# A change to a kernel

A Trainium2 kernel in Tile for eight cores. Each change is traced through the code before it is run; then its result is given, and at the end why.

## The inputs

From the reference program:

~~~python
kernel_name = 'mk_conv_seq_d1_conv_nchw256_86b073'
~~~

The reference program's inputs, by name, type and shape, before any split over the cores:

~~~text
x: bfloat16 [32, 256, 56, 56]
L0_conv_w1: bfloat16 [128, 128, 3, 3]
L0_conv_w2: bfloat16 [128, 128, 3, 3]
L0_conv_bn1_gamma: bfloat16 [128]
L0_conv_bn1_beta: bfloat16 [128]
L0_conv_bn1_mean: bfloat16 [128]
L0_conv_bn1_var: bfloat16 [128]
L0_conv_bn2_gamma: bfloat16 [128]
L0_conv_bn2_beta: bfloat16 [128]
L0_conv_bn2_mean: bfloat16 [128]
L0_conv_bn2_var: bfloat16 [128]
L0_conv_move0_bias: bfloat16 [128]
L0_conv_move1_bias: bfloat16 [128]
~~~

## The kernel

This version passes the check below.

~~~python
from concourse import mybir, bass
from concourse.libnrt import PhysicalAddress, logical_to_physical_core_id
from concourse.kernels.custom_comms.operand import get_peer_info
from concourse.masks import make_identity
BF = mybir.dt.bfloat16
F32 = mybir.dt.float32
OP = mybir.AluOpType
ACTF = mybir.ActivationFunctionType
EPS = 1e-5
NI = 4
HW = 56 * 56
CH = HW // 2
NCHUNK = 6 + 3 * NI
SLOTS = 4
ROWS = 7
G = 56 // ROWS
N = ROWS * 56
def input_shard_spec():
    return {}
def addr(arm, lg):
    return PhysicalAddress.from_phys(
        logical_to_physical_core_id(lg, arm.node_id_4), node_id=arm.node_id_4
    )
def kernel(tc, ins, outs):
    nc = tc.nc
    out = outs[0]
    x = ins["x"]
    ov = out.rearrange("(s k) (j f) h w -> k f j s (h w)", k=NI, f=4)
    pid = nc.sync.partition_id()
    root = pid == 0
    with (
        tc.sbuf_pool(name="const", bufs=1) as cst,
        tc.sbuf_pool(name="data", bufs=1) as dat,
        tc.sbuf_pool(name="work", bufs=3) as wk,
        tc.sbuf_pool(name="landp", bufs=SLOTS) as lp,
        tc.psum_pool(name="ps", bufs=5) as pp,
        tc.psum_pool(name="pss", bufs=1) as pss,
    ):
        A = [dat.tile([128, HW], BF, name=f"a{k}") for k in range(NI)]
        X2 = [[dat.tile([128, CH], BF, name=f"x2{k}{h}") for h in range(2)] for k in range(NI)]
        PU = [[dat.tile([128, CH], BF, name=f"pu{k}{h}") for h in range(2)] for k in range(NI // 2)]
        BA = [dat.tile([128, 58, 58], BF, name=f"ba{k}") for k in range(2)]
        BX = [dat.tile([128, 58, 58], BF, name=f"bx{k}") for k in range(2)]
        FA = dat.tile([128, HW], BF, name="fa")
        FX = dat.tile([128, CH], BF, name="fx")
        ident = cst.tile([128, 128], BF, name="ident")
        make_identity(nc, ident[:])
        prm = cst.tile([8, 128], BF, name="prm")
        prb = cst.tile([2, 128], BF, name="prb")
        pub = cst.tile([128, 2], BF, name="pub")
        w1r = cst.tile([128, 1152], BF, name="w1r")
        w2r = cst.tile([128, 1152], BF, name="w2r")
        xf = x.rearrange("b c h w -> b c (h w)")
        worker, feeder = pid != 0, pid == 1
        apid = nc.scalar.partition_id()
        gfeeder = nc.gpsimd.partition_id() == 1
        def own(k, lo, hi, p=pid):
            return xf[bass.ds(p * NI + k, 1), lo:hi, :].rearrange("o c f -> (o c) f")
        def half(h):
            return slice(CH * h, CH * h + CH)
        def load_pu(i, h, q=nc.sync, p=pid):
            for b in range(2):
                q.dma_start(
                    out=PU[i][h][64 * b : 64 * b + 64, :], in_=own(2 * i + b, 192, 256, p)[:, half(h)]
                )
        def load_x2(k, q=nc.sync, p=pid, **kw):
            for h in range(2):
                q.dma_start(out=X2[k][h][64:128, :], in_=own(k, 128, 192, p)[:, half(h)], **kw)
        def vec(n):
            return ins["L0_conv_" + n].rearrange("(o c) -> o c", o=1)
        bu0 = ins["L0_conv_move0_bias"].rearrange("(c o) -> c o", o=1)[64:128]
        bo1 = ins["L0_conv_move1_bias"].rearrange("(c t) -> c t", t=2)[:, 1:2]
        w2v = ins["L0_conv_w2"].rearrange("(j t) i h w -> t j (i h w)", t=2)
        def bias_pu(i, h):
            p = PU[i][h][:]
            nc.vector.tensor_scalar(p, p, pubf[:, 0:1], pubf[:, 1:2], OP.add, OP.add)
        def bias_x2(k):
            for h in range(2):
                p = X2[k][h][64:128, :]
                nc.vector.tensor_scalar(p, p, b0x, None, OP.add)
        def border(t):
            nc.vector.memset(t[:, 0:1, :], 0.0)
            nc.vector.memset(t[:, 57:58, :], 0.0)
            nc.vector.memset(t[:, 1:57, 0:1], 0.0)
            nc.vector.memset(t[:, 1:57, 57:58], 0.0)
        pubf = cst.tile([128, 2], F32, name="pubf")
        def weights(wr, permute, nm):
            wb = cst.tile([128, 9, 128], BF, name="wb")
            wT = cst.tile([128, 9, 128], BF, name=f"wT{nm}")
            if permute:
                o = wb[:].rearrange("p k (t j) -> p k t j", t=2)
                i = wr[:].rearrange("p (j t k) -> p k t j", t=2, k=9)
                for k in range(9):
                    nc.vector.tensor_scalar(o[:, k], i[:, k], 0.0, 0.5, OP.is_ge, OP.subtract)
            else:
                i = wr[:].rearrange("p (c k) -> p k c", k=9)
                nc.vector.tensor_scalar(wb[:], i, 0.0, 0.5, OP.is_ge, OP.subtract)
            pt = pss.tile([128, 2, 8, 128], BF, name="pt")
            ptf = pt[:].rearrange("p a b c -> p (a b) c")
            for k in range(9):
                nc.tensor.transpose(ptf[:, k], wb[:, k], ident[:])
            nc.vector.tensor_copy(wT[:, 0:5], ptf[:, 0:5])
            nc.scalar.copy(wT[:, 5:9], ptf[:, 5:9])
            return wT
        def binarize(dst, src, r0, r1):
            nc.vector.tensor_scalar(
                dst[:, 1 + r0 : 1 + r1, 1:57],
                src.rearrange("p (h w) -> p h w", w=56),
                0.0, 0.5, OP.is_ge, OP.subtract,
            )
        def binarize_a(k, h):
            binarize(BA[k % 2], A[k][:, half(h)], 28 * h, 28 * h + 28)
        b0x = b1e = s1 = c1 = s2 = c2 = hi1 = lo1 = w1T = w2T = None
        def conv(wT, src, g):
            ps = pp.tile([128, ROWS, 56], F32, name="ps")
            for k in range(9):
                dy, dx = divmod(k, 3)
                nc.tensor.matmul(
                    ps[:], lhsT=wT[:, k], rhs=src[:, ROWS * g + dy : ROWS * g + dy + ROWS, dx : dx + 56],
                    start=(k == 0), stop=(k == 8),
                )
            return ps
        gp = nc.gpsimd
        SYNC = mybir.DependencyInfo(mybir.DependencyClass.Sync, mybir.DependencyReason.DATA)
        def route(src, dst):
            i = get_peer_info(src, dst)
            return i.peer_pid, i.peer_routing_id, i.peer_dma_mask
        def arms():
            for arm in gp.switch_core_id(n=256):
                r = arm.logical % 8
                yield arm, r, [addr(arm, arm.logical - r + q) for q in range(8)]
        def signal(sem, local, arm, to, release):
            p, rid, mask = route(arm.pa, to)
            gp.remote_sem_update(sem, local, p, rid, mask & -mask, release=release)
        def transfer(dst, src, sem, local, arm, to):
            p, rid, mask = route(arm.pa, to)
            gp.remote_dma(dst, src, sem, local, p, rid, mask)
            return mask.bit_count()
        def top_up(sem, n):
            if n:
                gp.sem_inc(sem, n)
        slots = []
        ends = []
        def credit():
            i = len(slots)
            land = lp.tile([128, 7, CH], BF, name="land")
            cr = tc.alloc_semaphore(f"credit{i}")
            told = tc.alloc_semaphore(f"told{i}")
            slots.append((land, cr))
            ends.append((told, 7))
            now = tc.alloc_semaphore(f"now{i}")
            with tc.tile_critical(name=f"credit{i}", done={(now, 1): [land[:]]}):
                gp.clobber_nop([gp.lower_ap(land[:])])
                gp.sem_inc(now, 1)
                for arm, r, peers in arms():
                    if r == 0:
                        for q in range(1, 8):
                            signal(cr, told, arm, peers[q], [land[:]])
                    else:
                        top_up(told, 7)
        stores = []
        def store(land, parts):
            done = []
            for dst, src in parts:
                d = nc.sync.dma_start(out=dst, in_=src, cond=root)
                if len(stores) >= 2:
                    for e in stores[-2]:
                        tc.add_manual_dep(d.ins, e.ins.name, SYNC)
                done.append(d)
            stores.append(done)
        sent = [0]
        def send(tile, pieces, parts, credits=0):
            i = sent[0]
            sent[0] += 1
            while len(slots) < credits:
                credit()
            if i == len(slots):
                slots.append((lp.tile([128, 7, CH], BF, name="land"), None))
            land, cr = slots[i]
            got = tc.alloc_semaphore(f"got{i}")
            out_ = tc.alloc_semaphore(f"out{i}")
            n = len(pieces)
            ends.append((out_, 16 * n))
            issued = tc.alloc_semaphore(f"issued{i}")
            with tc.tile_critical(
                name=f"send{i}", done={(issued, 1): [land[:], tile[:]]}
            ):
                gp.clobber_nop([gp.lower_ap(land[:])])
                gp.keepalive_nop([gp.lower_ap(src) for _, _, src in pieces])
                for arm, r, peers in arms():
                    if r:
                        if cr is not None:
                            gp.wait_ge(cr, 1)
                        m = 0
                        for p0, p1, src in pieces:
                            w = src.shape[-1]
                            m += transfer(land[p0:p1, r - 1, 0:w], src, got, out_, arm, peers[0])
                        top_up(out_, 16 * n - m)
                        top_up(got, 80 * n)
                    else:
                        top_up(out_, 16 * n)
                gp.sem_inc(issued, 1)
            seen = tc.alloc_semaphore(f"seen{i}")
            with tc.tile_critical(name=f"arrived{i}", done={(seen, 1): [land[:]]}):
                nc.sync.clobber_nop([nc.sync.lower_ap(land[:])])
                nc.sync.wait_ge(got, 80 * n)
                nc.sync.sem_inc(seen, 1)
            store(land, parts(land))
        fsem = {}
        def feed(k):
            got, out_, done = (tc.alloc_semaphore(f"f{n}{k}") for n in ("got", "out", "issued"))
            fsem[k] = got, out_
            parts = [(A[k][:], FA[:])]
            parts += [(X2[k][h][64:128, :], FX[64 * h : 64 * h + 64, :]) for h in range(2)]
            with tc.tile_critical(
                name=f"feed{k}", done={(done, 1): [A[k][:], X2[k][0][:], X2[k][1][:], FA[:], FX[:]]}
            ):
                gp.clobber_nop([gp.lower_ap(d) for d, _ in parts])
                gp.keepalive_nop([gp.lower_ap(d) for _, d in parts])
                for arm, r, peers in arms():
                    if r == 1:
                        assert 48 == sum(transfer(d, f, got, out_, arm, peers[0]) for d, f in parts)
                    else:
                        top_up(out_, 48)
                    if r:
                        top_up(got, 48)
                gp.sem_inc(done, 1)
        def fed(k):
            seen = tc.alloc_semaphore(f"fed{k}")
            with tc.tile_critical(
                name=f"fed{k}", done={(seen, 1): [A[k][:], X2[k][0][:], X2[k][1][:]]}
            ):
                gp.clobber_nop([gp.lower_ap(t) for t in (A[k][:], X2[k][0][64:128, :], X2[k][1][64:128, :])])
                gp.wait_ge(fsem[k][0], 48)
                gp.sem_inc(seen, 1)
        def stage(k, q=nc.gpsimd):
            if k > 1:
                free = tc.alloc_semaphore(f"free{k}")
                with tc.tile_critical(name=f"free{k}", done={(free, 1): [FA[:], FX[:]]}):
                    gp.clobber_nop([gp.lower_ap(t[:]) for t in (FA, FX)])
                    gp.wait_ge(fsem[k - 1][1], 48)
                    gp.sem_inc(free, 1)
            c = feeder if q is nc.sync else gfeeder
            q.dma_start(out=FA[:], in_=xf[k, 0:128, :], cond=c)
            for h in range(2):
                q.dma_start(out=FX[64 * h : 64 * h + 64, :], in_=xf[k, 128:192, half(h)], cond=c)
        def load(k):
            nc.sync.dma_start(out=A[k][:], in_=own(k, 0, 128), cond=worker)
            load_x2(k, cond=worker)
        def st(dst, src):
            nc.sync.dma_start(out=dst, in_=src, cond=root)
        def send_p(i, h, c0, c1_, credits=0):
            cs = slice(CH * h + c0, CH * h + c1_)
            def parts(land):
                return [
                    (ov[2 * i + b, 3][:, 1:, cs], land[64 * b : 64 * b + 64, :, 0 : c1_ - c0])
                    for b in range(2)
                ]
            send(PU[i][h], [(0, 128, PU[i][h][:, c0:c1_])], parts, credits)
        def own_p(i, h):
            for b in range(2):
                st(ov[2 * i + b, 3][:, 0, half(h)], PU[i][h][64 * b : 64 * b + 64, :])
        def send_q(k, credits):
            def parts(land):
                return [(ov[k, 1][:, 1:, half(h)], land[64 * h : 64 * h + 64]) for h in range(2)]
            a = A[k]
            send(a, [(64 * h, 64 * h + 64, a[64:128, half(h)]) for h in range(2)], parts, credits)
            st(ov[k, 1][:, 0, :], a[64:128, :])
        def send_r(k, h, credits):
            x2 = X2[k][h]
            def parts(land):
                return [(ov[k, 2 * q][:, 1:, half(h)], land[64 * q : 64 * q + 64]) for q in range(2)]
            send(x2, [(0, 128, x2[:])], parts, credits)
            for q in range(2):
                st(ov[k, 2 * q][:, 0, half(h)], x2[64 * q : 64 * q + 64, :])
        def evict(ps, s, c):
            t = wk.tile([128, N], F32, name="t")
            nc.scalar.activation(
                t[:], ps[:].rearrange("p h w -> p (h w)"), ACTF.Identity, bias=c[:], scale=s[:]
            )
            return t
        def conv1(k, mid=None):
            a, bx = A[k], BX[k % 2]
            for g in range(G):
                cs = slice(N * g, N * g + N)
                x2 = X2[k][g // (G // 2)][:, N * (g % (G // 2)) : N * (g % (G // 2)) + N]
                t = evict(conv(w1T, BA[k % 2], g), s1, c1)
                nc.vector.tensor_tensor(a[:, cs], t[:], a[:, cs], OP.add)
                nc.vector.tensor_scalar(x2[0:64], a[0:64, cs], 1.0, -1.0, OP.min, OP.max)
                nc.vector.tensor_scalar(
                    a[64:128, cs], a[64:128, cs], hi1[64:128], lo1[64:128], OP.min, OP.max
                )
                binarize(bx, x2, ROWS * g, ROWS * g + ROWS)
                if g == G // 2 and mid:
                    mid()
        def conv2(k, credits, mid=None):
            bx = BX[k % 2]
            for g in range(G):
                x2 = X2[k][g // (G // 2)][:, N * (g % (G // 2)) : N * (g % (G // 2)) + N]
                t = evict(conv(w2T, bx, g), s2, c2)
                nc.vector.tensor_tensor(x2, t[:], x2, OP.add)
                nc.vector.tensor_scalar(x2, x2, 1.0, -1.0, OP.min, OP.max)
                if g == G // 2 - 1:
                    send_r(k, 0, credits[0])
                if g == G // 2 and mid:
                    mid()
            send_r(k, 1, credits[1])
        def prepare(k):
            for h in range(2):
                binarize_a(k, h)
            bias_x2(k)
        with tc.manual_schedule():
            load_pu(0, 0)
            for h, q in enumerate((nc.scalar, nc.gpsimd)):
                q.dma_start(out=pub[64 * h : 64 * h + 64, 0:1], in_=bu0)
                q.dma_start(out=pub[64 * h : 64 * h + 64, 1:2], in_=bo1)
            nc.sync.dma_start(
                out=w1r[:], in_=ins["L0_conv_w1"].rearrange("o i h w -> o (i h w)")
            )
            for h in range(2):
                nc.sync.dma_start(out=A[0][:, half(h)], in_=own(0, 0, 128)[:, half(h)])
            for i, n in enumerate(["move0_bias", "move1_bias"]):
                nc.scalar.dma_start(out=prb[i : i + 1, :], in_=vec(n))
            for m, base in ((1, 0), (2, 4)):
                for i, n in enumerate(["gamma", "beta", "mean", "var"]):
                    nc.gpsimd.dma_start(out=prm[base + i : base + i + 1, :], in_=vec(f"bn{m}_{n}"))
            load_pu(0, 1)
            load_x2(0, nc.scalar, apid)
            for t in range(2):
                nc.scalar.dma_start(out=w2r[64 * t : 64 * t + 64, :], in_=w2v[t])
            load_pu(1, 0)
            border(BA[0])
            nc.vector.tensor_copy(pubf[:], pub[:])
            bias_pu(0, 0)
            w1T = weights(w1r, False, "1")
            for h in range(2):
                binarize_a(0, h)
            own_p(0, 0)
            send_p(0, 0, 0, 392)
            load_pu(1, 1)
            send_p(0, 0, 392, 784)
            bias_pu(0, 1)
            stage(1, nc.sync)
            load(1)
            send_p(0, 0, 784, CH)
            load(2)
            send_p(0, 1, 0, CH)
            own_p(0, 1)
            load(3)
            pq = pss.tile([128, 6, 16], F32, name="pq")
            pr2 = prm[:].rearrange("r (j t) -> r t j", t=2)
            prb2 = prb[:].rearrange("r (j t) -> r t j", t=2)
            def columns(q, c0, rows, lo, hi):
                nc.tensor.matmul(
                    pq[0:64, q, c0 : c0 + rows], lhsT=lo, rhs=ident[0:rows, 0:rows], start=True, stop=True
                )
                nc.tensor.matmul(
                    pq[64:128, q, c0 : c0 + rows], lhsT=hi, rhs=ident[0:rows, 0:rows], start=True, stop=True
                )
            bl, bu, be, bo = prb[:, 0:64], prb[:, 64:128], prb2[:, 0], prb2[:, 1]
            for q, h in enumerate((bu, bo, bl, be)):
                columns(q, 0, 2, h, h)
            bv = cst.tile([128, 4, 2], F32, name="bv")
            nc.vector.tensor_copy(bv[:], pq[:, 0:4, 0:2])
            b0x, b1e = bv[64:128, 2, 0:1], bv[64:128, 3, 1:2]
            pq2 = pss.tile([128, 6, 16], F32, name="pq")
            pq = pq2
            columns(4, 0, 8, prm[:, 0:64], prm[:, 64:128])
            columns(5, 0, 8, pr2[:, 0], pr2[:, 1])
            pv = cst.tile([128, 2, 8], F32, name="pv")
            nc.vector.tensor_copy(pv[:], pq[:, 4:6, 0:8])
            sd = cst.tile([128, 2], F32, name="sd")
            for q in range(2):
                nc.vector.tensor_scalar(sd[:, q : q + 1], pv[:, q, 4 * q + 3 : 4 * q + 4], EPS, None, OP.add)
            nc.scalar.activation(sd[:], sd[:], ACTF.Sqrt)
            nc.vector.reciprocal(sd[:], sd[:])
            def bn_vectors(q, nm):
                inv = cst.tile([128, 1], F32, name=f"inv{nm}")
                s = cst.tile([128, 1], F32, name=f"s{nm}")
                c = cst.tile([128, 1], F32, name=f"c{nm}")
                gamma, beta, mean = (pv[:, q, 4 * q + i : 4 * q + i + 1] for i in range(3))
                nc.vector.tensor_tensor(inv[:], gamma, sd[:, q : q + 1], OP.mult)
                nc.vector.tensor_scalar(s[:], inv[:], 4.0, None, OP.mult)
                nc.vector.tensor_tensor(c[:], mean, inv[:], OP.mult)
                nc.vector.tensor_tensor(c[:], beta, c[:], OP.subtract)
                return s, c
            s1, c1 = bn_vectors(0, "1")
            s2, c2 = bn_vectors(1, "2")
            hi1 = cst.tile([128, 1], F32, name="hi1")
            lo1 = cst.tile([128, 1], F32, name="lo1")
            nc.vector.memset(hi1[0:64], 1.0)
            nc.vector.memset(lo1[0:64], -1.0)
            nc.vector.tensor_scalar(hi1[64:128], b1e, 1.0, None, OP.add)
            nc.vector.tensor_scalar(lo1[64:128], b1e, -1.0, None, OP.add)
            nc.vector.tensor_tensor(c1[64:128], c1[64:128], b1e, OP.add)
            border(BX[0])
            bias_x2(0)
            bias_pu(1, 0)
            bias_pu(1, 1)
            send_p(1, 0, 0, CH, 5)
            own_p(1, 0)
            feed(1)
            send_p(1, 1, 0, CH, 6)
            own_p(1, 1)
            border(BA[1])
            border(BX[1])
            fed(1)
            stage(2)
            conv1(0)
            w2T = weights(w2r, True, "2")
            send_q(0, 8)
            feed(2)
            conv2(0, (9, 10), lambda: prepare(1))
            fed(2)
            stage(3)
            conv1(1, lambda: prepare(2))
            send_q(1, 11)
            feed(3)
            conv1(2)
            send_q(2, 12)
            fed(3)
            conv2(1, (13, 14), lambda: prepare(3))
            conv1(3)
            send_q(3, 16)
            conv2(2, (17, 18))
            conv2(3, (18, 18))
            fin = tc.alloc_semaphore("fin")
            with tc.tile_critical(name="fin", done={(fin, 1): [FA[:], FX[:]]}):
                gp.keepalive_nop([gp.lower_ap(FA[:]), gp.lower_ap(FX[:])])
                for sem, n in ends + [(fsem[k][1], 48) for k in fsem]:
                    gp.wait_ge(sem, n)
                gp.sem_inc(fin, 1)
~~~

## The check

Each version is built for the chip and then run in the instruction-level simulator with its race detector on. The run must end, and the outputs must be finite and agree with the reference within bounds. A version can fail by a data race, a semaphore race, a deadlock, NaN or inf, wrong values, a read of memory that it has not written, or a refusal by the build. The simulator fills memory that was never written with NaN and refuses most reads of bytes that still belong to an earlier tile. Tile gives a tile its slot at its first write; tiles of one tag take their slots in the order in which the code first writes them, while other ready work may be reordered; a deadlock over slots is found when the kernel is built.

## Change 1, to the kernel above

~~~diff
--- before.py
+++ after.py
@@ -10,7 +10,7 @@
 NI = 4
 HW = 56 * 56
 CH = HW // 2
-NCHUNK = 6 + 3 * NI
+NCHUNK = 7 + 3 * NI
 SLOTS = 4
 ROWS = 7
 G = 56 // ROWS
@@ -74,31 +74,32 @@
         def bias_pu(i, h):
             p = PU[i][h][:]
             nc.vector.tensor_scalar(p, p, pubf[:, 0:1], pubf[:, 1:2], OP.add, OP.add)
-        def bias_x2(k):
-            for h in range(2):
-                p = X2[k][h][64:128, :]
-                nc.vector.tensor_scalar(p, p, b0x, None, OP.add)
+        def bias_x2(k, h):
+            p = X2[k][h][64:128, :]
+            nc.vector.tensor_scalar(p, p, b0x, None, OP.add)
         def border(t):
             nc.vector.memset(t[:, 0:1, :], 0.0)
             nc.vector.memset(t[:, 57:58, :], 0.0)
             nc.vector.memset(t[:, 1:57, 0:1], 0.0)
             nc.vector.memset(t[:, 1:57, 57:58], 0.0)
         pubf = cst.tile([128, 2], F32, name="pubf")
-        def weights(wr, permute, nm):
+        def signs1():
             wb = cst.tile([128, 9, 128], BF, name="wb")
-            wT = cst.tile([128, 9, 128], BF, name=f"wT{nm}")
-            if permute:
-                o = wb[:].rearrange("p k (t j) -> p k t j", t=2)
-                i = wr[:].rearrange("p (j t k) -> p k t j", t=2, k=9)
-                for k in range(9):
-                    nc.vector.tensor_scalar(o[:, k], i[:, k], 0.0, 0.5, OP.is_ge, OP.subtract)
-            else:
-                i = wr[:].rearrange("p (c k) -> p k c", k=9)
-                nc.vector.tensor_scalar(wb[:], i, 0.0, 0.5, OP.is_ge, OP.subtract)
+            i = w1r[:].rearrange("p (c k) -> p k c", k=9)
+            nc.vector.tensor_scalar(wb[:], i, 0.0, 0.5, OP.is_ge, OP.subtract)
+            return wb
+        def signs2(wb, k):
+            o = wb[:].rearrange("p k (t j) -> p k t j", t=2)
+            i = w2r[:].rearrange("p (j t k) -> p k t j", t=2, k=9)
+            nc.vector.tensor_scalar(o[:, k], i[:, k], 0.0, 0.5, OP.is_ge, OP.subtract)
+        def turn(wb):
             pt = pss.tile([128, 2, 8, 128], BF, name="pt")
             ptf = pt[:].rearrange("p a b c -> p (a b) c")
             for k in range(9):
                 nc.tensor.transpose(ptf[:, k], wb[:, k], ident[:])
+            return ptf
+        def copy_out(ptf, nm):
+            wT = cst.tile([128, 9, 128], BF, name=f"wT{nm}")
             nc.vector.tensor_copy(wT[:, 0:5], ptf[:, 0:5])
             nc.scalar.copy(wT[:, 5:9], ptf[:, 5:9])
             return wT
@@ -140,15 +141,16 @@
             if n:
                 gp.sem_inc(sem, n)
         slots = []
-        ends = []
+        told, outs_, now, issued, seen = (
+            tc.alloc_semaphore(n) for n in ("told", "out", "now", "issued", "seen")
+        )
+        ends = {told: 0, outs_: 0}
         def credit():
             i = len(slots)
             land = lp.tile([128, 7, CH], BF, name="land")
             cr = tc.alloc_semaphore(f"credit{i}")
-            told = tc.alloc_semaphore(f"told{i}")
             slots.append((land, cr))
-            ends.append((told, 7))
-            now = tc.alloc_semaphore(f"now{i}")
+            ends[told] += 7
             with tc.tile_critical(name=f"credit{i}", done={(now, 1): [land[:]]}):
                 gp.clobber_nop([gp.lower_ap(land[:])])
                 gp.sem_inc(now, 1)
@@ -178,10 +180,9 @@
                 slots.append((lp.tile([128, 7, CH], BF, name="land"), None))
             land, cr = slots[i]
             got = tc.alloc_semaphore(f"got{i}")
-            out_ = tc.alloc_semaphore(f"out{i}")
+            out_ = outs_
             n = len(pieces)
-            ends.append((out_, 16 * n))
-            issued = tc.alloc_semaphore(f"issued{i}")
+            ends[out_] += 16 * n
             with tc.tile_critical(
                 name=f"send{i}", done={(issued, 1): [land[:], tile[:]]}
             ):
@@ -200,7 +201,6 @@
                     else:
                         top_up(out_, 16 * n)
                 gp.sem_inc(issued, 1)
-            seen = tc.alloc_semaphore(f"seen{i}")
             with tc.tile_critical(name=f"arrived{i}", done={(seen, 1): [land[:]]}):
                 nc.sync.clobber_nop([nc.sync.lower_ap(land[:])])
                 nc.sync.wait_ge(got, 80 * n)
@@ -226,13 +226,13 @@
                         top_up(got, 48)
                 gp.sem_inc(done, 1)
         def fed(k):
-            seen = tc.alloc_semaphore(f"fed{k}")
+            met = tc.alloc_semaphore(f"fed{k}")
             with tc.tile_critical(
-                name=f"fed{k}", done={(seen, 1): [A[k][:], X2[k][0][:], X2[k][1][:]]}
+                name=f"fed{k}", done={(met, 1): [A[k][:], X2[k][0][:], X2[k][1][:]]}
             ):
                 gp.clobber_nop([gp.lower_ap(t) for t in (A[k][:], X2[k][0][64:128, :], X2[k][1][64:128, :])])
                 gp.wait_ge(fsem[k][0], 48)
-                gp.sem_inc(seen, 1)
+                gp.sem_inc(met, 1)
         def stage(k, q=nc.gpsimd):
             if k > 1:
                 free = tc.alloc_semaphore(f"free{k}")
@@ -279,21 +279,22 @@
                 t[:], ps[:].rearrange("p h w -> p (h w)"), ACTF.Identity, bias=c[:], scale=s[:]
             )
             return t
-        def conv1(k, mid=None):
+        def conv1(k, hook=None, ready=()):
             a, bx = A[k], BX[k % 2]
+            ready = list(ready)
             for g in range(G):
                 cs = slice(N * g, N * g + N)
                 x2 = X2[k][g // (G // 2)][:, N * (g % (G // 2)) : N * (g % (G // 2)) + N]
-                t = evict(conv(w1T, BA[k % 2], g), s1, c1)
+                t = evict(ready.pop(0) if ready else conv(w1T, BA[k % 2], g), s1, c1)
                 nc.vector.tensor_tensor(a[:, cs], t[:], a[:, cs], OP.add)
                 nc.vector.tensor_scalar(x2[0:64], a[0:64, cs], 1.0, -1.0, OP.min, OP.max)
                 nc.vector.tensor_scalar(
                     a[64:128, cs], a[64:128, cs], hi1[64:128], lo1[64:128], OP.min, OP.max
                 )
                 binarize(bx, x2, ROWS * g, ROWS * g + ROWS)
-                if g == G // 2 and mid:
-                    mid()
-        def conv2(k, credits, mid=None):
+                if hook:
+                    hook(g)
+        def conv2(k, credits, hook=None):
             bx = BX[k % 2]
             for g in range(G):
                 x2 = X2[k][g // (G // 2)][:, N * (g % (G // 2)) : N * (g % (G // 2)) + N]
@@ -302,13 +303,9 @@
                 nc.vector.tensor_scalar(x2, x2, 1.0, -1.0, OP.min, OP.max)
                 if g == G // 2 - 1:
                     send_r(k, 0, credits[0])
-                if g == G // 2 and mid:
-                    mid()
+                if hook:
+                    hook(g)
             send_r(k, 1, credits[1])
-        def prepare(k):
-            for h in range(2):
-                binarize_a(k, h)
-            bias_x2(k)
         with tc.manual_schedule():
             load_pu(0, 0)
             for h, q in enumerate((nc.scalar, nc.gpsimd)):
@@ -324,17 +321,18 @@
             for m, base in ((1, 0), (2, 4)):
                 for i, n in enumerate(["gamma", "beta", "mean", "var"]):
                     nc.gpsimd.dma_start(out=prm[base + i : base + i + 1, :], in_=vec(f"bn{m}_{n}"))
-            load_pu(0, 1)
-            load_x2(0, nc.scalar, apid)
-            for t in range(2):
-                nc.scalar.dma_start(out=w2r[64 * t : 64 * t + 64, :], in_=w2v[t])
+            load_pu(0, 1, nc.scalar, apid)
             load_pu(1, 0)
             border(BA[0])
             nc.vector.tensor_copy(pubf[:], pub[:])
             bias_pu(0, 0)
-            w1T = weights(w1r, False, "1")
-            for h in range(2):
-                binarize_a(0, h)
+            wb1 = signs1()
+            binarize_a(0, 0)
+            w1T = copy_out(turn(wb1), "1")
+            binarize_a(0, 1)
+            load_x2(0, nc.scalar, apid)
+            for t in range(2):
+                nc.scalar.dma_start(out=w2r[64 * t : 64 * t + 64, :], in_=w2v[t])
             own_p(0, 0)
             send_p(0, 0, 0, 392)
             load_pu(1, 1)
@@ -344,9 +342,10 @@
             load(1)
             send_p(0, 0, 784, CH)
             load(2)
-            send_p(0, 1, 0, CH)
+            send_p(0, 1, 0, 784)
             own_p(0, 1)
             load(3)
+            first = [conv(w1T, BA[0], g) for g in range(2)]
             pq = pss.tile([128, 6, 16], F32, name="pq")
             pr2 = prm[:].rearrange("r (j t) -> r t j", t=2)
             prb2 = prb[:].rearrange("r (j t) -> r t j", t=2)
@@ -394,39 +393,54 @@
             nc.vector.tensor_scalar(lo1[64:128], b1e, -1.0, None, OP.add)
             nc.vector.tensor_tensor(c1[64:128], c1[64:128], b1e, OP.add)
             border(BX[0])
-            bias_x2(0)
+            for h in range(2):
+                bias_x2(0, h)
+            send_p(0, 1, 784, CH, 5)
             bias_pu(1, 0)
-            bias_pu(1, 1)
-            send_p(1, 0, 0, CH, 5)
+            send_p(1, 0, 0, CH, 6)
             own_p(1, 0)
             feed(1)
-            send_p(1, 1, 0, CH, 6)
+            wb2 = cst.tile([128, 9, 128], BF, name="wb2")
+            def first_hook(g):
+                if g == 1:
+                    bias_pu(1, 1)
+                if g == 2:
+                    border(BA[1])
+                    border(BX[1])
+                for k in range(2 * g, min(2 * g + 2, 9)):
+                    signs2(wb2, k)
+            def prepare(k):
+                def hook(g):
+                    if g in (2, 4):
+                        binarize_a(k, g // 2 - 1)
+                    if g in (5, 6):
+                        bias_x2(k, g - 5)
+                return hook
+            send_p(1, 1, 0, CH, 7)
             own_p(1, 1)
-            border(BA[1])
-            border(BX[1])
             fed(1)
             stage(2)
-            conv1(0)
-            w2T = weights(w2r, True, "2")
-            send_q(0, 8)
+            conv1(0, first_hook, first)
+            w2T = copy_out(turn(wb2), "2")
+            send_q(0, 9)
             feed(2)
-            conv2(0, (9, 10), lambda: prepare(1))
+            conv2(0, (10, 11), prepare(1))
             fed(2)
             stage(3)
-            conv1(1, lambda: prepare(2))
-            send_q(1, 11)
+            conv1(1, prepare(2))
+            send_q(1, 12)
             feed(3)
             conv1(2)
-            send_q(2, 12)
+            send_q(2, 13)
             fed(3)
-            conv2(1, (13, 14), lambda: prepare(3))
+            conv2(1, (14, 15), prepare(3))
             conv1(3)
-            send_q(3, 16)
-            conv2(2, (17, 18))
-            conv2(3, (18, 18))
+            send_q(3, 17)
+            conv2(2, (18, 19))
+            conv2(3, (19, 19))
             fin = tc.alloc_semaphore("fin")
             with tc.tile_critical(name="fin", done={(fin, 1): [FA[:], FX[:]]}):
                 gp.keepalive_nop([gp.lower_ap(FA[:]), gp.lower_ap(FX[:])])
-                for sem, n in ends + [(fsem[k][1], 48) for k in fsem]:
+                for sem, n in [*ends.items()] + [(fsem[k][1], 48) for k in fsem]:
                     gp.wait_ge(sem, n)
                 gp.sem_inc(fin, 1)
~~~

### Trace

1. The diff, hunk by hunk.
   - `NCHUNK` 18→19; no printed line reads it.
   - `bias_x2` takes a half.
   - `weights` splits into `signs1`, `signs2`, `turn`, `copy_out` (tags `wb`, `pt`, `wT1`, `wT2`).
   - `told`, `outs_`, `now`, `issued`, `seen` become one semaphore each; `ends` becomes a dict of totals.
   - `fed` renames its local to `met`.
   - `conv1`/`conv2` call `hook(g)` every trip; `conv1` accepts ready PSUM tiles; `prepare` changes form.
   - `load_pu(0, 1)` goes to the scalar queue; `load_x2(0)` and the w2 loads come later.
   - `send_p(0, 1)` splits at 784.
   - Two convolutions are issued early.
   - `bias_pu(1, 1)`, two borders and the w2 signs move into `first_hook`.
   - Credit numbers rise by one.

2. Do sends and credits still match? The sends are 0, 1, 2 (`PU[0][0]`), 3, 4 (`PU[0][1]`), 5 and 6 (`PU[1]`), 7 (q0), 8, 9 (r0), 10 (q1), 11 (q2), 12, 13 (r1), 14 (q3), 15, 16 (r2), 17, 18 (r3): nineteen. Send 4 with `credits=5` makes slot 4, which needs land 0. Send 7 with 9 makes slots 7 and 8, needing lands 3 and 4. Send 14 with 17 makes 15 and 16, needing lands 11 and 12. Send 16 with 19 makes 18, needing land 14. Each needed land belongs to a send already written, so no slot cycle appears here.

3. Do the split pieces cover the chunk? Send 3 takes columns 0:784 and send 4 takes 784:1568. The stores use `cs` 1568:2352 and 2352:3136 and read `land[..., 0:784]`, exactly what was transferred. `bias_pu(0, 1)` stands before both.

4. Can the shared end counts be met early? `ends[told] += 7` runs for 15 credited slots: 105. `ends[out_] += 16 * n` covers 15 one-piece and 4 two-piece sends: 23 × 16 = 368. Only `fin` waits on them, at the full total, which partial completions cannot reach. For `now`, `issued` and `seen`, the text `(issued, 1)` stays while the semaphore is reused. Whether the builder reads 1 as an absolute value or an increment on its own running count is not printed, so this remains open.

5. Space. Data: `A` 25088, `X2` 25088, `PU` 12544, four padded borders tiles 4 × 6752 = 27008, `FA` 6272, `FX` 3136: 99136. Land: 4 × 21952 = 87808. Work: 3 × 1568 = 4704. Constants: six weight tiles of 2304 = 13824, three of 256 = 768, small padded ones about 448: 15040. Sum 206688 against about 208 KiB, leaving about 6,100 bytes. PSUM: `ps` 5 banks, `pt` 4096 bytes = 2, `pq` 1: eight, as before. The two early tiles occupy two of the five `ps` slots and are evicted first.

6. Is `wb2` complete before `turn(wb2)`? The hook writes k = 0,1 at g = 0; 2,3 at g = 1; 4,5 at g = 2; 6,7 at g = 3; 8 at g = 4; nothing at g = 5 to 7. All nine are written. `w2r` is loaded earlier. The early convolutions g = 0, 1 read rows 0 to 15 of `BA[0]`, after its border and `binarize_a(0, 0)`, with `w1T` copied out.

7. `prepare(k)`: halves are binarized at g = 2 and 4, biases added at g = 5 and 6. `prepare(2)` writes `BA[0]` while `conv1(1)` reads `BA[1]`; `prepare(3)` runs after `fed(3)`. `border(BA[1])` and `border(BX[1])` at g = 2 of `conv1(0)` precede item 1's use. These close.

8. Who biases `PU[1][1]` before it is sent? The new order is `send_p(1, 1, 0, CH, 7)`, `own_p(1, 1)`, `fed(1)`, `stage(2)`, then `conv1(0, first_hook, first)`. Only at g = 1 does the hook run `bias_pu(1, 1)`, whose `nc.vector.tensor_scalar(p, p, ...)` writes `PU[1][1]` in place. The removed call stood before the send. The send therefore names the raw tile, and the bias becomes a later write to the same bytes.

9. What orders that write after the transfer's read? The send's critical section publishes `done={(issued, 1): [land[:], tile[:]]}`, and `gp.sem_inc(issued, 1)` comes right after the `transfer` calls. It reports issue only. The completion semaphore `out_` is waited on only in `fin`. The Trainium skill's DMA page says completion is known when the full semaphore increment has arrived; issuing alone gives no such order. On cores 1 to 7 the Vector write can hence overlap the remote DMA still reading 128 × 3136 bytes.

10. Does another chain close it? `conv1(0)` on Vector depends on PSUM, `s1`, `c1`, `A[0]` and `X2[0]`, among others; none of these waits for send 6's `out_` or `got`. `arrived6` is a sync wait protecting `land`, not `PU`. Compare `stage`, which waits `fsem[k - 1][1]` for 48 before overwriting `FA`; no similar wait guards `PU[1][1]`. Earlier code never wrote a tile again after giving it to `send`. The access pair stays unordered on every schedule.

11. Values as well: `own_p(1, 1)` on the root is an ordinary DMA in trace order before the bias, so the fourth-group channels of items 2 and 3, second half, leave without the two biases. If those biases are nonzero, the result would be finite and wrong at the comparison.

12. Weighing. Counts, space, credits and the weight pipeline close. The moved `bias_pu(1, 1)` gives two faults: an unordered write against the remote DMA's source read, which the detector should meet during the run, and unbiased output found only at the end. The reused `issued` semaphore adds an open doubt. A data race on `PU[1][1]` is forecast first, with wrong values as the alternative if the detector does not see the remote DMA's source read.

Verdict before the run: it fails with a data race (chance of passing: 4 in 100).

### Result

The version failed with a data race.

~~~text
concourse.bass_interp.WorkerRaceCondition: Worker process crashed during simulation: 2 (exit code 1), 3 (exit code 1), 4 (exit code 1), 5 (exit code 1), 6 (exit code 1), 8 (exit code 1)
Worker 2 raised bass_rust.RaceCondition: Single-core race (core 1)
WRITE(pu11_129) without proper synchronization with prior op READ(pu11_129) that updates out to 112, but this WRITE only waited on out >= 0. The prior op reads the source of core 1's remote-DMA group 9: 0 of 1 directions arrived. The prior op is SDMA packets on hostgen queue block 1 (after this core's REBASE #1) engines 0,1,2,3,4,5,6,7,8,9,10,11,12,13,14,15 (#9 on engine 0).
Prior Instruction I-9001 :  PL RemoteDMAHostgenTriggerAnt wait:S[credit6]>=1 out=[dt.bfloat16@land_8260_set:[[10976, 128], [1, 1568]]] in=[dt.bfloat16@pu11_129_set:[[1568, 128], [1, 1568]]] local_sem_update=SyncUpdate(sync_type='semaphore', id=102, ant_name='out', update_mode='sem-add-imm', update_value=16, update_reg=None) dma_engine_masks=[65535] alu_ops=[0] n_srcs=[1] n_dsts=[1] dst_core_ids=[4] dst_routing_ids=[0] dst_write_sems=[118] dst_write_sem_names=['got6'] src_core_ids=[256] src_read_sems=[256] src_read_sem_names=['']  layer=timed_kernel
Current Instruction I-10107 : DVE TensorScalarPtr wait:S[DMAHW0_88]>=80 out=[dt.bfloat16@pu11_129_set:[[1568, 128], [1, 1568]]] in=[dt.bfloat16@pu11_129_set:[[1568, 128], [1, 1568]], dt.float32@pubf_150_set:[[2, 128], [1, 1]], dt.float32@pubf_150_set+1:[[2, 128], [1, 1]]] op0=AluOpType.add reverse0=False op1=AluOpType.add reverse1=False apply_transpose=False is_tensor_scalar_addr=False is_scalar_tensor_tensor=False is_tensor_tensor_scan=False negate_second_output=False  layer=timed_kernel
Prior Instruction Traceback:
File "kernel.py", line 419, in kernel
send_p(1, 1, 0, CH, 7)
File "kernel.py", line 259, in send_p
send(PU[i][h], [(0, 128, PU[i][h][:, c0:c1_])], parts, credits)
File "kernel.py", line 198, in send
m += transfer(land[p0:p1, r - 1, 0:w], src, got, out_, arm, peers[0])
~~~

## Trying a fix

Steps 8 to 10 found it: I-10107 is `bias_pu(1, 1)` on `pu11_129`, I-9001 is send 6 reading it, with `out` due at 112 and waited to 0. The bias must precede `send_p(1, 1, 0, CH, 7)` and `own_p(1, 1)`, which also cures step 11; a wait would not.

~~~diff
--- before.py
+++ after.py
@@ -403,6 +403,4 @@
             wb2 = cst.tile([128, 9, 128], BF, name="wb2")
             def first_hook(g):
-                if g == 1:
-                    bias_pu(1, 1)
                 if g == 2:
                     border(BA[1])
@@ -417,4 +415,5 @@
                         bias_x2(k, g - 5)
                 return hook
+            bias_pu(1, 1)
             send_p(1, 1, 0, CH, 7)
             own_p(1, 1)
~~~

The send and `own_p(1, 1)` now read the biased tile, and nothing writes `PU[1][1]` afterwards. No tile, semaphore or slot is added, so the space total and credit order stay. The remaining risk is a fault that the race hid: the reused `now`, `issued` and `seen` counts of step 5, or a race on the shared `out` and `told`. Both totals are waited for only at `fin`, so a pass is likely. Chance of passing: 88 in 100.

The patched version passed the check.

The run confirms that the race is gone and that no second fault stops the check; the patched version was not run on a chip. The patch cures the fault: no line writes `PU[1][1]` after its send and its store. It gives up the placement of that bias inside `conv1(0)`, so its Vector instruction again stands ahead of that convolution. Neither hunk was tested alone.

## Why change 1 failed

The deciding rule, from the message and the Trainium skill's DMA page, is that the full completion count shows a transfer to be over; `issued` reports issue alone. Before the change the lines had the same send and the same release, and were protected by order: `bias_pu(1, 1)` ran first and no later line wrote the tile. By that rule a chip would be harmed too (not run): the receiver could get biased, unbiased or mixed bytes, and `own_p(1, 1)` stores unbiased ones on the root.

The trace in hindsight. Steps 8 and 9 decided it, and both hold. The recount agrees: 19 sends, 15 credits giving 105, 23 pieces giving 368, 206688 bytes with about 6,100 left.

Step 4 left open how the builder reads the reused `(issued, 1)`; the try names step 5 for this doubt, but step 5 counts space. The patched version keeps those lines and passes, so that doubt is settled for this check. Step 11's unbiased output is a second real fault by the printed order. No run reached it, and the patched version lacks it because the send and `own_p(1, 1)` follow the bias. Step 12 ranked the race first, as the message shows.

To carry over. When an in-place update is moved to a later hook, check that every send and every store of that tile moved behind it; where a write does follow a remote DMA's source read, look for a wait on the transfer's completion count, since an issue semaphore does not supply it.
